# A change to a kernel

A Trainium2 kernel in Tile for eight cores. Each change is traced through the code before it is run; then its result is given, and at the end why.

## The inputs

From the reference program:

~~~python
kernel_name = 'mk_macaron_d1_jaxref_r8_261d13'
~~~

The reference program's inputs, by name, type and shape, before any split over the cores:

~~~text
L0_attn_resid: bfloat16 [4, 1024, 128]
L0_attn_W_Q: bfloat16 [128, 16, 64]
L0_attn_W_K: bfloat16 [128, 16, 64]
L0_attn_W_V: bfloat16 [128, 16, 64]
L0_attn_W_out: bfloat16 [64, 16, 128]
L0_attn_b_out: bfloat16 [128]
L0_ffn_wqkv: bfloat16 [2, 128, 1536]
L0_ffn_q_scale: bfloat16 [2, 64]
L0_ffn_k_scale: bfloat16 [2, 64]
L0_ffn_wo: bfloat16 [2, 512, 128]
L0_ffn_ln_g: bfloat16 [2, 128]
L0_ffn_ln_b: bfloat16 [2, 128]
L0_ffn_w1: bfloat16 [2, 128, 682]
L0_ffn_b1: bfloat16 [2, 682]
L0_ffn_w2: bfloat16 [2, 341, 128]
L0_ffn_b2: bfloat16 [2, 128]
~~~

## The kernel

This version passes the check below. Parts that the changes do not touch are left out, as marked.

~~~python
import math
import numpy as np
import ml_dtypes
import concourse.bass as bass
import concourse.tile as tile
from concourse import mybir
from concourse.replica_groups import get_cc_xor_peer_info
from concourse.libnrt import (
    get_dma_mask_from_physical,
    logical_to_physical_core_id,
    CoreAddress,
)
BF = mybir.dt.bfloat16
F32 = mybir.dt.float32
AF = mybir.ActivationFunctionType
OP = mybir.AluOpType
ET = mybir.EngineType
T = 580
OFF = 444
HEADS = 8
CHUNKS = [(0, 324), (324, 256)]
TILES = [(0, 68, 0, 68)] + [(4 + 64 * (m - 1), 128, 4 + 64 * m, 64) for m in range(1, 9)]
BLOCKS = [(0, 68)] + [(68 + 128 * i, 128) for i in range(4)]
HT = [(0, 128), (128, 128), (256, 85)]
def input_shard_spec():
    return {}
def _tables():
    half = np.arange(0, 64, 2, dtype=np.float64)
    inv = 1.0 / 10000.0 ** (half / 64)
    t = np.arange(T, dtype=np.float64)
    fr = t[None, :] * inv[:, None]
    base = (half + 0.4 * 64) / (1.4 * 64)
    power = (t - 288) / 32.0
    sc = base[:, None] ** power[None, :]
    c, s = np.cos(fr), np.sin(fr)
    tab = np.stack([c * sc, s * sc, c / sc, s / sc], 0)
    tab = np.tile(tab[:, None], (1, 4, 1, 1)).reshape(4, 128, T)
    return np.ascontiguousarray(tab.transpose(1, 0, 2)).astype(np.float32)
class K:
    def __init__(self, tc, ins, outs):
        self.tc, self.nc, self.ins, self.outs = tc, tc.nc, ins, outs
def kernel(tc, ins, outs):
    nc = tc.nc
    A = lambda n: ins[n]
# ... lines 45 to 47 left out
    with ExitStack() as st:
        cp = st.enter_context(tc.tile_pool(name="const", bufs=1))
        wk = st.enter_context(tc.tile_pool(name="work", bufs=2))
        ps = st.enter_context(tc.tile_pool(name="psum", bufs=1, space=bass.MemoryType.PSUM))
        TSET = {AF.Ln: "natural_log_exp_and_others", AF.Exp: "natural_log_exp_and_others",
                AF.Gelu: "gelu_and_others"}
        tstate = {"set": None, "pre": None, "users": []}
        def nosync(inst, to, why):
            tc.add_manual_dep(
                inst.ins,
                to.ins.name,
                mybir.DependencyInfo(
                    mybir.DependencyClass.NoSync, mybir.DependencyReason.DATA
                ),
                reason=why,
            )
        def actf(dst, src, func, **kw):
            ts = TSET.get(func)
            if ts is not None and ts != tstate["set"]:
                pre = nc.scalar.preload_act_table_set(ts)
                for u in tstate["users"]:
                    nosync(pre, u, "activation table order")
                if tstate["pre"] is not None:
                    nosync(pre, tstate["pre"], "activation table order")
                tstate.update(set=ts, pre=pre, users=[])
            i = nc.scalar.activation(dst, src, func, **kw)
            if ts is not None:
                nosync(i, tstate["pre"], "activation table order")
                tstate["users"].append(i)
            return i
        pid = nc.partition_id()
# ... lines 79 to 81 left out
        def const_np(eng, arr, name):
            d = nc.inline_tensor(arr.astype(ml_dtypes.bfloat16), name=name)
            t = cp.tile(list(arr.shape), BF, name=name + "_sb")
            eng.dma_start(out=t[:], in_=d[tuple(slice(None) for _ in arr.shape)])
            return t
        eye = np.eye(128)
        p = np.arange(128)
        blk = (p[:, None] // 32 == p[None, :] // 32).astype(np.float64)
        c64 = np.arange(64)
        band = ((c64[None, :] <= p[:, None]) & (p[:, None] <= 64 + c64[None, :])).astype(np.float64)
        band = (band - 1.0) * 1e30
        c68 = np.arange(68)
        band0 = np.zeros((128, 68))
        band0[:68] = (p[:68, None] <= c68[None, :]) & (c68[None, :] - p[:68, None] <= 64)
        band0 = (band0 - 1.0) * 1e30
        tri = (p[:, None] <= p[None, :]).astype(np.float64)
        allc = np.concatenate(
            [eye, eye - 1.0 / 128, np.full((128, 128), 1.0 / 128), blk, tri, band, band0], 1
        )
        xt = cp.tile([128, 5, 128], BF, name="xt")
        rf = resid[:, :, :].rearrange("b s d -> (b s) d")
        nc.sync.dma_start(
            out=xt[:, 1:5, :],
            in_=rf[bass.ds(roff + 68, 512), :].rearrange("(b p) d -> p b d", p=128),
        )
        cc_ = const_np(nc.scalar, allc, "consts")
        nc.sync.dma_start(out=xt[0:68, 0, :], in_=rf[bass.ds(roff, 68), :])
        wqkv = cp.tile([128, 2, 1536], BF, name="wqkv")
        nc.scalar.dma_start(out=wqkv[:, 0, :], in_=A("L0_ffn_wqkv")[0, :, :])
        vec = cp.tile([128, 128], BF, name="vec")
        nc.vector.memset(vec[:], 0.0)
        nc.sync.dma_start(
            out=vec[0:4, 0:32], in_=A("L0_ffn_q_scale")[:, :].rearrange("l (h d) -> (l h) d", h=2)
        )
        nc.sync.dma_start(
            out=vec[4:8, 0:32], in_=A("L0_ffn_k_scale")[:, :].rearrange("l (h d) -> (l h) d", h=2)
        )
        tabd = nc.inline_tensor(_tables().astype(ml_dtypes.bfloat16), name="rotary_tables")
        tabs = cp.tile([128, 4, T], BF, name="tabs")
        nc.scalar.dma_start(out=tabs[:], in_=tabd[:, :, :])
        nc.sync.dma_start(out=vec[8:10, :], in_=A("L0_ffn_ln_g")[:, :])
        nc.sync.dma_start(out=vec[10:12, :], in_=A("L0_ffn_ln_b")[:, :])
        nc.sync.dma_start(out=vec[12:14, :], in_=A("L0_ffn_b2")[:, :])
        nc.sync.dma_start(out=vec[14:15, :], in_=A("L0_attn_b_out")[:].unsqueeze(0))
# ... lines 126 to 132 left out
        w1 = cp.tile([128, 2, 682], BF, name="w1")
        nc.scalar.dma_start(out=w1[:], in_=A("L0_ffn_w1")[:, :, :].rearrange("l d n -> d l n"))
        wo = cp.tile([128, 2, 4, 128], BF, name="wo")
# ... lines 136 to 138 left out
        w2 = cp.tile([128, 2, 3, 128], BF, name="w2")
# ... lines 140 to 146 left out
        )
        nc.sync.dma_start(out=wqkv[:, 1, :], in_=A("L0_ffn_wqkv")[1, :, :])
        wat = cp.tile([128, 3, 512], BF, name="wat")
        hoff = nc.snap(hf * 512)
        for i, nm in enumerate(("L0_attn_W_Q", "L0_attn_W_K", "L0_attn_W_V")):
            nc.sync.dma_start(
                out=wat[:, i, :],
                in_=A(nm)[:, :, :].rearrange("d h k -> d (h k)")[:, bass.ds(hoff, 512)],
            )
        wout = cp.tile([128, 4, 128], BF, name="wout")
        h8 = nc.snap(hf * 8)
        for j in range(2):
            nc.sync.dma_start(
                out=wout[64 * j : 64 * j + 64, :, :],
                in_=A("L0_attn_W_out")[:, bass.ds(h8, 8), :].rearrange(
# ... lines 162 to 164 left out
        IDN = cc_[:, 0:128]
        CEN = cc_[:, 128:256]
        ONE = cc_[:, 256:384]
        BLK = cc_[:, 384:512]
        TRI = cc_[:, 512:640]
        BAND = cc_[:, 640:704]
        BAND0 = cc_[:, 704:772]
        fc = cp.tile([128, 2], F32, name="fc")
        nc.vector.memset(fc[:, 0:1], 1e-5)
        nc.vector.memset(fc[:, 1:2], 0.5 * 17 * math.log(2.0))
        IHALF = cp.tile([128, 128], BF, name="ihalf")
        nc.vector.tensor_scalar_mul(IHALF[:], IDN, 0.5)
        def mm2(name="mm"):
            return ps.tile([128, 2, 512], F32, name=name, tag="mm", bufs=3)
        def sm1(name="sm"):
            return ps.tile([128, 512], F32, name=name, tag="sm", bufs=2)
        nc.vector.tensor_copy(
            vec[0:8, 32:128].rearrange("p (r d) -> p r d", r=3),
            vec[0:8, 0:32].unsqueeze(1).to_broadcast([8, 3, 32]),
        )
        vt = mm2()
        vtb = vt[:].rearrange("p a b -> p (a b)").bitcast(BF)
        nc.tensor.transpose(vtb[:, 0:128], vec[:], IDN)
        col = cp.tile([128, 32], F32, name="col")
        nc.vector.tensor_copy(col[:], vtb[:, 0:32])
        lbb = cp.tile([128, 2], BF, name="lbb")
        nc.vector.tensor_copy(lbb[:], vtb[:, 10:12])
        LG = lambda l: col[:, 8 + l : 9 + l]
        B2 = lambda l: col[:, 12 + l : 13 + l]
        BOUT = col[:, 14:15]
        def B1C(l, part, i):
            r = 24 + 2 * l + part if i == 2 else 16 + (l * 2 + part) * 2 + i
            return col[0 : HT[i][1], r : r + 1]
        wqk = cp.tile([128, 2, 2, 2, 2, 4, 32], BF, name="wqk")
# ... lines 199 to 206 left out
        w1f = cp.tile([128, 2, 682], BF, name="w1f")
        b1c = cp.tile([128, 2, 6], F32, name="b1c")
        w2h = cp.tile([128, 3, 128], BF, name="w2h")
        b2h = cp.tile([128, 1], F32, name="b2h")
        for l in range(2):
# ... lines 212 to 223 left out
            for part in range(2):
                for i, (o, n) in enumerate(HT):
                    c = part * 3 + i
                    nc.vector.tensor_tensor(
                        b1c[0:n, l, c : c + 1],
                        pb[0:n, 0, c : c + 1],
                        B1C(l, part, i),
                        OP.add,
                    )
        nc.vector.tensor_scalar_mul(w2h[:, 0:2, :], w2[:, 1, 0:2, :], 0.5)
        nc.vector.tensor_scalar_mul(w2h[0:85, 2, :], w2[0:85, 1, 2, :], 0.5)
        nc.vector.tensor_scalar_mul(b2h[:], B2(1), 0.5)
        tb = cp.tile([128, 2, 2, 2, 2, T], BF, name="tb")
        for l in range(2):
            for qk in range(2):
                g = 8.0 if qk == 0 else 1.0
                for half in range(2):
                    cs = col[:, 4 * qk + 2 * l + half : 1 + 4 * qk + 2 * l + half]
                    co = col[:, 4 * qk + 2 * l + 1 - half : 2 + 4 * qk + 2 * l - half]
                    nc.vector.tensor_scalar(
                        tb[:, l, qk, 0, half, :], tabs[:, 2 * qk, :], cs, g, OP.mult, OP.mult
                    )
                    nc.vector.tensor_scalar(
                        tb[:, l, qk, 1, half, :],
                        tabs[:, 2 * qk + 1, :],
                        co,
                        -g if half == 0 else g,
                        OP.mult,
                        OP.mult,
                    )
        vb = [cp.tile([128, 10, 8, 65], BF, name=f"vb{i}") for i in range(2)]
        for v in vb:
            nc.gpsimd.memset(v[:, :, :, 64:65], 1.0)
        NREC = 128
        recs = cp.tile([128, NREC, 8], F32, name="recs")
        nc.gpsimd.memset(recs[:], 1.0)
        recn = [0]
        def ln_T(src, dst, n):
            pt = mm2()
            nc.tensor.matmul(pt[:, 0, :n], lhsT=CEN, rhs=src, start=True, stop=True)
            sq = wk.tile([128, 512], BF, name="lnsq")
            actf(sq[:, :n], pt[:, 0, :n], AF.Square)
            nc.tensor.matmul(pt[:, 1, :n], lhsT=ONE, rhs=sq[:, :n], start=True, stop=True)
            lv = wk.tile([128, 512], F32, name="lnlv")
            actf(lv[:, :n], pt[:, 1, :n], AF.Ln, bias=fc[:, 0:1])
            rs = wk.tile([128, 512], F32, name="lnrs")
            actf(rs[:, :n], lv[:, :n], AF.Exp, scale=-0.5)
            nc.vector.tensor_tensor(dst, pt[:, 0, :n], rs[:, :n], OP.mult)
        def skew(S, X, c0, n):
            nc.vector.tensor_copy(S[0:64, c0 : c0 + n], X[0:64, c0 : c0 + n])
            nc.vector.tensor_copy(S[64:128, c0 + 1 : c0 + 1 + n], X[64:128, c0 : c0 + n])
        def newS(name):
            S = wk.tile([128, T + 2], BF, name=name, bufs=1)
            nc.gpsimd.memset(S[64:128, 0:1], 0.0)
            return S
        def attn_half(l, X, S, fi):
            raw = wk.tile([128, 2, 2, 2, T], BF, name="raw", tag="raw", bufs=1)
            sq = wk.tile([128, 2, 2, 2, T], BF, name="sq", tag="sq", bufs=1)
            lnb = wk.tile([128, 2, 2, 324], F32, name="lnb", bufs=1)
            rn = wk.tile([128, 2, 2, T], BF, name="rn", bufs=1)
            rot = wk.tile([128, 2, 2, 2, T], BF, name="rot", tag="rot", bufs=1)
            u = wk.tile([128, 2, 324], BF, name="u", bufs=2)
            X2 = wk.tile([128, T], BF, name="X2", bufs=1)
            S2 = newS("S2")
            v = vb[l]
            for ci, (c0, n) in enumerate(CHUNKS):
                cs = slice(c0, c0 + n)
                for qk in range(2):
                    for g in range(2):
                        pt = mm2()
                        for half in range(2):
                            nc.tensor.matmul(
                                pt[:, half, :n],
                                lhsT=wqk[:, l, qk, g, half, :, :].rearrange("p h d -> p (h d)"),
                                rhs=S[:, cs],
                                start=True,
                                stop=True,
                            )
                        actf(raw[:, qk, g, :, cs], pt[:, :, :n], AF.Copy)
                        if g == 0:
                            actf(sq[:, qk, g, :, cs], pt[:, :, :n], AF.Square)
                        else:
                            nc.gpsimd.tensor_tensor(
                                sq[:, qk, g, :, cs],
                                raw[:, qk, g, :, cs],
                                raw[:, qk, g, :, cs],
                                OP.mult,
                            )
                    pt = mm2()
                    for g in range(2):
                        for half in range(2):
                            nc.tensor.matmul(
                                pt[:, g, :n],
                                lhsT=BLK,
                                rhs=sq[:, qk, g, half, cs],
                                start=half == 0,
                                stop=half == 1,
                            )
                    actf(
                        lnb[:, qk, :, :n], pt[:, :, :n], AF.Ln, scale=float(2**17)
                    )
                    actf(
                        rn[:, qk, :, cs], lnb[:, qk, :, :n], AF.Exp, scale=-0.5, bias=fc[:, 1:2]
                    )
                    nc.vector.tensor_scalar_min(rn[:, qk, :, cs], rn[:, qk, :, cs], 1e12)
                    for g in range(2):
                        R = rot[:, qk, g, :, cs]
                        nc.vector.tensor_tensor(
                            R, raw[:, qk, g, :, cs], tb[:, l, qk, 0, :, cs], OP.mult
                        )
                        uu = wk.tile([128, 2, 324], BF, name="u", bufs=2)
                        for half in range(2):
                            nc.vector.tensor_tensor(
                                uu[:, half, :n],
                                raw[:, qk, g, 1 - half, cs],
                                tb[:, l, qk, 1, half, cs],
                                OP.mult,
                            )
                        nc.gpsimd.tensor_tensor(R, R, uu[:, :, :n], OP.add)
                        nc.vector.tensor_tensor(
                            R,
                            R,
                            rn[:, qk, g, cs].unsqueeze(1).to_broadcast([128, 2, n]),
                            OP.mult,
                        )
                for m in (0, 2, 4) if ci == 0 else (6, 8):
                    k0, nk, q0, nq = TILES[m]
                    pt = mm2()
                    nc.tensor.matmul(
                        pt[0:nk, 0, :],
                        lhsT=S[:, k0 : k0 + nk],
                        rhs=wqkv[:, l, 1024:1536],
                        start=True,
                        stop=True,
                    )
                    src = pt[0:nk, 0, :].rearrange("p (h d) -> p h d", h=8)
                    nc.vector.tensor_copy(v[0:nk, m, :, 0:64], src)
                if ci == 0:
                    nc.sync.dma_start(out=v[0:64, 1], in_=v[4:68, 0])
                    nc.sync.dma_start(out=v[64:128, 1:5:2], in_=v[0:64, 2:6:2])
                    nc.sync.dma_start(out=v[0:64, 3], in_=v[64:128, 2])
                else:
                    nc.sync.dma_start(out=v[0:64, 5:9:2], in_=v[64:128, 4:8:2])
                    nc.sync.dma_start(out=v[64:128, 5:9:2], in_=v[0:64, 6:10:2])
            for ci, (c0, n) in enumerate(CHUNKS):
                cs = slice(c0, c0 + n)
                tl = [m for m in range(9) if c0 <= TILES[m][2] < c0 + n]
                pbs = []
                for g in range(2):
                    scs = [mm2("sc") for _ in range(2)]
                    w0 = 68 if ci == 0 else 0
                    for h in range(4):
                        nc.tensor.matmul(
                            scs[h // 2][:, h % 2, w0 : w0 + 256].rearrange("p (w c) -> p w c", c=64),
                            lhsT=IDN,
                            rhs=BAND.unsqueeze(1).to_broadcast([128, 4, 64]),
                            start=True,
                            stop=False,
                            skip_group_check=True,
                        )
                        if ci == 0:
                            nc.tensor.matmul(
                                scs[h // 2][0:68, h % 2, 0:68],
                                lhsT=cc_[:, 0:68],
                                rhs=BAND0,
                                start=False,
                                stop=False,
                                skip_group_check=True,
                            )
                    for m in tl:
                        k0, nk, q0, nq = TILES[m]
                        o = q0 - c0
                        for half in range(2):
                            for h in range(4):
                                nc.tensor.matmul(
                                    scs[h // 2][0:nk, h % 2, o : o + nq],
                                    lhsT=rot[32 * h : 32 * h + 32, 1, g, half, k0 : k0 + nk],
                                    rhs=rot[32 * h : 32 * h + 32, 0, g, half, q0 : q0 + nq],
                                    start=False,
                                    stop=half == 1,
                                    skip_group_check=True,
                                    tile_position=(32 * h, 0),
                                )
                    pb = wk.tile([128, 4, 256], BF, name="pb", bufs=3)
                    pb0 = None
                    if ci == 0:
                        pb0 = wk.tile([68, 4, 68], BF, name="pb0", bufs=2)
                        for x in range(2):
                            actf(
                                pb0[:, 2 * x : 2 * x + 2, :], scs[x][0:68, :, 0:68], AF.Exp
                            )
                    for x in range(2):
                        actf(
                            pb[:, 2 * x : 2 * x + 2, :], scs[x][:, :, w0 : w0 + 256], AF.Exp
                        )
                    pbs.append((pb0, pb))
                zT = wk.tile([128, 4, 324], BF, name="zT", bufs=2)
                bl = [b for b in BLOCKS if c0 <= b[0] < c0 + n]
                for b0, nb in bl:
                    z = mm2("z")
                    ml = [m for m in tl if b0 <= TILES[m][2] < b0 + nb]
                    for g in range(2):
                        pb0, pb = pbs[g]
                        for h in range(4):
                            for m in ml:
                                k0, nk, q0, nq = TILES[m]
                                if m == 0:
                                    lh = pb0[0:68, h, :]
                                else:
                                    o = q0 - c0 - (68 if ci == 0 else 0)
                                    lh = pb[:, h, o : o + 64]
                                nc.tensor.matmul(
                                    z[q0 - b0 : q0 - b0 + nq, g, h * 65 : h * 65 + 65],
                                    lhsT=lh,
                                    rhs=v[0:nk, m, g * 4 + h, :],
                                    start=True,
                                    stop=True,
                                )
                    zv = z[0:nb, :, 0:260].rearrange("p g (h d) -> p g h d", h=4)
                    rc = recs[0:nb, recn[0], :].rearrange("p (g h) -> p g h", g=2)
                    recn[0] += 1
                    nc.vector.reciprocal(rc, zv[:, :, :, 64])
                    zn = wk.tile([128, 512], BF, name="zn", bufs=2)
                    for g in range(2):
                        nc.vector.tensor_tensor(
                            zn[0:nb, g * 256 : g * 256 + 256].rearrange("p (h d) -> p h d", h=4),
                            zv[:, g, :, 0:64],
                            rc[:, g, :].unsqueeze(2).to_broadcast([nb, 4, 64]),
                            OP.mult,
                        )
                    tp = sm1("tp")
                    tpb = tp[:].bitcast(BF)
                    for j in range(4):
                        nc.tensor.transpose(
                            tpb[:, j * 128 : j * 128 + nb],
                            zn[0:nb, j * 128 : j * 128 + 128],
                            cc_[0:nb, 0:nb],
                        )
                    nc.vector.tensor_copy(
                        zT[:, :, b0 - c0 : b0 - c0 + nb],
                        tpb[:, 0:512].rearrange("p (j c) -> p j c", j=4)[:, :, 0:nb],
                    )
                po = sm1("po")
                for j in range(4):
                    nc.tensor.matmul(
                        po[:, :n],
                        lhsT=wo[:, l, j, :],
                        rhs=zT[:, j, :n],
                        start=j == 0,
                        stop=j == 3,
                    )
                nc.vector.tensor_tensor(X2[:, cs], po[:, :n], X[:, cs], OP.add)
                skew(S2, X2, c0, n)
            return X2, S2
        def glu_act(l, S2):
            hn = wk.tile([128, T], BF, name="hn", bufs=1)
            for c0, n in CHUNKS:
                ln_T(S2[:, c0 : c0 + n], hn[:, c0 : c0 + n], n)
            act = wk.tile([128, 3, T], BF, name="act")
            for c0, n in CHUNKS:
                for i, (o, m) in enumerate(HT):
                    pt = mm2()
                    for part in range(2):
                        nc.tensor.matmul(
                            pt[0:m, part, :n],
                            lhsT=w1f[:, l, part * 341 + o : part * 341 + o + m],
                            rhs=hn[:, c0 : c0 + n],
                            start=True,
                            stop=True,
                        )
                    gl = wk.tile([128, 324], BF, name="gl", bufs=3)
                    actf(
                        gl[0:m, :n], pt[0:m, 1, :n], AF.Gelu, bias=b1c[0:m, l, 3 + i : 4 + i]
                    )
                    nc.vector.scalar_tensor_tensor(
                        act[0:m, i, c0 : c0 + n],
                        pt[0:m, 0, :n],
                        b1c[0:m, l, i : i + 1],
                        gl[0:m, :n],
                        OP.add,
                        OP.mult,
                    )
            return act
        def ffn(xT, fi, final):
            X = wk.tile([128, T], BF, name="X0", bufs=1)
            S = newS("S0")
# ... lines 510 to 512 left out
            X, S = attn_half(0, X, S, fi)
            act = glu_act(0, S)
            X3 = wk.tile([128, T], BF, name="X3", bufs=1)
# ... lines 516 to 530 left out
            X, S = attn_half(1, X3, S3, fi)
            act = glu_act(1, S)
            if not final:
                x1 = cp.tile([128, T], BF, name="x1")
# ... lines 535 to 554 left out
            y = cp.tile([128, 5, 128], BF, name="y")
# ... lines 556 to 574 left out
        b2row = cp.tile([128, 128], F32, name="b2row")
        b2m = cp.tile([128, 128], BF, name="b2m")
        nc.vector.tensor_copy(b2m[:], B2(1).to_broadcast([128, 128]))
        pt = mm2()
        nc.tensor.matmul(pt[:, 0, 0:128], lhsT=b2m[:], rhs=IHALF[:], start=True, stop=True)
        nc.vector.tensor_copy(b2row[:], pt[:, 0, 0:128])
        xT = cp.tile([128, T], BF, name="xT")
        tp = sm1("tp")
        tpb = tp[:].bitcast(BF)
        for bi, (b0, nb) in enumerate(BLOCKS):
            nc.tensor.transpose(tpb[:, b0 : b0 + nb], xt[0:nb, bi, :], cc_[0:nb, 0:nb])
        nc.vector.tensor_copy(xT[:], tpb[:, 0:T])
        xg = cp.tile([128, 1024], BF, name="xg")
        pr = cp.tile([128, T], BF, name="pr")
        yg = cp.tile([128, 8, 5, 128], BF, name="yg")
# ... lines 590 to 614 left out
        xn = cp.tile([128, 1024], BF, name="xn")
        for c in range(0, 1024, 512):
            ln_T(xg[:, c : c + 512], xn[:, c : c + 512], 512)
        QT = wk.tile([128, 4, 1024], BF, name="QT", tag="raw", bufs=1)
        KT = wk.tile([128, 4, 1024], BF, name="KT", tag="rot", bufs=1)
        va = wk.tile([128, 8, 8, 65], BF, name="va", tag="sq", bufs=1)
# ... lines 621 to 650 left out
        pp = cp.tile([128, 1024], BF, name="pp")
        for qc in range(2):
            znq = [wk.tile([128, 512], BF, name=f"znq{i}", bufs=1) for i in range(4)]
            for j in range(4):
                z = ps.tile([128, 2, 512], F32, name="zc", tag="mm", bufs=3)
                nk = 4 * qc + 4
                for kt in range(nk):
# ... lines 658 to 660 left out
                    sct = ps.tile([128, 2, 512], F32, name="scc", tag="mm", bufs=3)
# ... lines 662 to 669 left out
                    pe = wk.tile([128, 2, 512], BF, name="pe", bufs=4)
# ... lines 671 to 699 left out
            zT = wk.tile([128, 4, 512], BF, name="zTa", bufs=1)
# ... lines 701 to 732 left out
        own = cp.tile([128, T], F32, name="own")
# ... lines 734 to 736 left out
        x2T = cp.tile([128, T], BF, name="x2T")
# ... lines 738 to 779 left out
~~~

## The check

Each version is built for the chip and then run in the instruction-level simulator with its race detector on. The run must end, and the outputs must be finite and agree with the reference within bounds. A version can fail by a data race, a semaphore race, a deadlock, NaN or inf, wrong values, a read of memory that it has not written, or a refusal by the build. The simulator fills memory that was never written with NaN and refuses most reads of bytes that still belong to an earlier tile. Tile gives a tile its slot at its first write; tiles of one tag take their slots in the order in which the code first writes them, while other ready work may be reordered; a deadlock over slots is found when the kernel is built. The race detector takes semaphore waits and drains, with what follows from them, as order. Queue order serves between TensorE's matmuls and transposes, except in the row-tile case below; on another engine it does not order a compute instruction's write after an earlier compute instruction's read, whatever the distance. It also counts as data races, when nothing orders them, two engines on one PSUM bank and 32-partition quadrant, reads included; two matmuls from different row tiles of one tiling mode into one bank and quadrant; and two Pool instructions in which different Q7 cores both read or both write the same 16 partitions, the cores being counted from each operand's start partition. A wait on an engine's compute instruction covers its earlier compute instructions. Most reads of SBUF or PSUM bytes last written under another tensor's name are refused, padding included.

## Change 1, to the kernel above

~~~diff
--- before.py
+++ after.py
@@ -95,8 +95,17 @@
         band0[:68] = (p[:68, None] <= c68[None, :]) & (c68[None, :] - p[:68, None] <= 64)
         band0 = (band0 - 1.0) * 1e30
         tri = (p[:, None] <= p[None, :]).astype(np.float64)
+        mkl = np.zeros((128, 4, 128))
+        mkr = np.zeros((128, 4, 132))
+        for rr in range(4):
+            for h in range(4):
+                for k in range(32):
+                    mkl[32 * h + k, rr, 32 * rr + k] = 1.0
+                    mkr[32 * h + k, rr, 0:64] = band[32 * rr + k]
+                    mkr[32 * h + k, rr, 64:132] = band0[32 * rr + k]
         allc = np.concatenate(
-            [eye, eye - 1.0 / 128, np.full((128, 128), 1.0 / 128), blk, tri, band, band0], 1
+            [eye, eye - 1.0 / 128, np.full((128, 128), 1.0 / 128), blk, tri,
+             mkl.reshape(128, 512), mkr.reshape(128, 528)], 1
         )
         xt = cp.tile([128, 5, 128], BF, name="xt")
         rf = resid[:, :, :].rearrange("b s d -> (b s) d")
@@ -167,8 +176,8 @@
         ONE = cc_[:, 256:384]
         BLK = cc_[:, 384:512]
         TRI = cc_[:, 512:640]
-        BAND = cc_[:, 640:704]
-        BAND0 = cc_[:, 704:772]
+        MKL = cc_[:, 640:1152].rearrange("p (r c) -> p r c", r=4)
+        MKR = cc_[:, 1152:1680].rearrange("p (r c) -> p r c", r=4)
         fc = cp.tile([128, 2], F32, name="fc")
         nc.vector.memset(fc[:, 0:1], 1e-5)
         nc.vector.memset(fc[:, 1:2], 0.5 * 17 * math.log(2.0))
@@ -251,10 +260,12 @@
                         OP.mult,
                         OP.mult,
                     )
-        vb = [cp.tile([128, 10, 8, 65], BF, name=f"vb{i}") for i in range(2)]
-        for v in vb:
-            nc.gpsimd.memset(v[:, :, :, 64:65], 1.0)
-        NREC = 128
+        vb = [cp.tile([128, 10, 512], BF, name=f"vb{i}") for i in range(2)]
+        chk = cp.tile([16, 4, 324], F32, name="chk")
+        nc.vector.memset(chk[:], 1.0)
+        ONES64 = cp.tile([128, 64], BF, name="ones64")
+        nc.vector.memset(ONES64[:], 1.0)
+        NREC = 8
         recs = cp.tile([128, NREC, 8], F32, name="recs")
         nc.gpsimd.memset(recs[:], 1.0)
         recn = [0]
@@ -276,204 +287,191 @@
             S = wk.tile([128, T + 2], BF, name=name, bufs=1)
             nc.gpsimd.memset(S[64:128, 0:1], 0.0)
             return S
+        def qkv_chunk(l, S, ci, W):
+            raw, sq, lnb, rn, rot = W
+            v = vb[l]
+            c0, n = CHUNKS[ci]
+            cs = slice(c0, c0 + n)
+            for qk in range(2):
+                for g in range(2):
+                    pt = mm2()
+                    for half in range(2):
+                        nc.tensor.matmul(
+                            pt[:, half, :n],
+                            lhsT=wqk[:, l, qk, g, half, :, :].rearrange("p h d -> p (h d)"),
+                            rhs=S[:, cs],
+                            start=True,
+                            stop=True,
+                        )
+                    actf(raw[:, qk, g, :, cs], pt[:, :, :n], AF.Copy)
+                    if g == 0:
+                        actf(sq[:, qk, g, :, cs], pt[:, :, :n], AF.Square)
+                    else:
+                        nc.gpsimd.tensor_tensor(
+                            sq[:, qk, g, :, cs], raw[:, qk, g, :, cs], raw[:, qk, g, :, cs], OP.mult
+                        )
+                pt = mm2()
+                for g in range(2):
+                    for half in range(2):
+                        nc.tensor.matmul(
+                            pt[:, g, :n],
+                            lhsT=BLK,
+                            rhs=sq[:, qk, g, half, cs],
+                            start=half == 0,
+                            stop=half == 1,
+                        )
+                actf(lnb[:, qk, :, :n], pt[:, :, :n], AF.Ln, scale=float(2**17))
+                actf(rn[:, qk, :, cs], lnb[:, qk, :, :n], AF.Exp, scale=-0.5, bias=fc[:, 1:2])
+                nc.gpsimd.tensor_scalar_min(rn[:, qk, :, cs], rn[:, qk, :, cs], 1e12)
+                for g in range(2):
+                    R = rot[:, qk, g, :, cs]
+                    nc.vector.tensor_tensor(
+                        R, raw[:, qk, g, :, cs], tb[:, l, qk, 0, :, cs], OP.mult
+                    )
+                    uu = wk.tile([128, 2, 324], BF, name="u", bufs=4)
+                    for half in range(2):
+                        nc.vector.tensor_tensor(
+                            uu[:, half, :n],
+                            raw[:, qk, g, 1 - half, cs],
+                            tb[:, l, qk, 1, half, cs],
+                            OP.mult,
+                        )
+                    e = nc.vector if g == 0 else nc.gpsimd
+                    e.tensor_tensor(R, R, uu[:, :, :n], OP.add)
+                    nc.vector.tensor_tensor(
+                        R,
+                        R,
+                        rn[:, qk, g, cs].unsqueeze(1).to_broadcast([128, 2, n]),
+                        OP.mult,
+                    )
+            for m in (0, 2, 4) if ci == 0 else (6, 8):
+                k0, nk, q0, nq = TILES[m]
+                pt = mm2()
+                nc.tensor.matmul(
+                    pt[0:nk, 0, :],
+                    lhsT=S[:, k0 : k0 + nk],
+                    rhs=wqkv[:, l, 1024:1536],
+                    start=True,
+                    stop=True,
+                )
+                actf(v[0:nk, m, :], pt[0:nk, 0, :], AF.Copy)
+            if ci == 0:
+                nc.sync.dma_start(out=v[0:64, 1], in_=v[4:68, 0])
+                nc.sync.dma_start(out=v[64:128, 1:5:2], in_=v[0:64, 2:6:2])
+                nc.sync.dma_start(out=v[0:64, 3], in_=v[64:128, 2])
+            else:
+                nc.sync.dma_start(out=v[0:64, 5:9:2], in_=v[64:128, 4:8:2])
+                nc.sync.dma_start(out=v[64:128, 5:9:2], in_=v[0:64, 6:10:2])
+        def win_chunk(l, X, ci, W, X2, S2, fi):
+            rot = W[4]
+            v = vb[l]
+            c0, n = CHUNKS[ci]
+            cs = slice(c0, c0 + n)
+            tl = [m for m in range(9) if c0 <= TILES[m][2] < c0 + n]
+            w0 = 68 if ci == 0 else 0
+            pbs = []
+            for g in range(2):
+                scs = [mm2("sc") for _ in range(2)]
+                for rr in range(4):
+                    for h in range(4):
+                        nc.tensor.matmul(
+                            scs[h // 2][:, h % 2, w0 : w0 + 256].rearrange("p (w c) -> p w c", c=64),
+                            lhsT=MKL[32 * h : 32 * h + 32, rr, :],
+                            rhs=MKR[32 * h : 32 * h + 32, rr, 0:64]
+                            .unsqueeze(1)
+                            .to_broadcast([32, 4, 64]),
+                            start=rr == 0,
+                            stop=False,
+                            skip_group_check=True,
+                            tile_position=(32 * h, 0),
+                        )
+                if ci == 0:
+                    for rr in range(3):
+                        for h in range(4):
+                            nc.tensor.matmul(
+                                scs[h // 2][0:68, h % 2, 0:68],
+                                lhsT=MKL[32 * h : 32 * h + 32, rr, 0:68],
+                                rhs=MKR[32 * h : 32 * h + 32, rr, 64:132],
+                                start=False,
+                                stop=False,
+                                skip_group_check=True,
+                                tile_position=(32 * h, 0),
+                            )
+                for m in tl:
+                    k0, nk, q0, nq = TILES[m]
+                    o = q0 - c0
+                    for half in range(2):
+                        for h in range(4):
+                            nc.tensor.matmul(
+                                scs[h // 2][0:nk, h % 2, o : o + nq],
+                                lhsT=rot[32 * h : 32 * h + 32, 1, g, half, k0 : k0 + nk],
+                                rhs=rot[32 * h : 32 * h + 32, 0, g, half, q0 : q0 + nq],
+                                start=False,
+                                stop=half == 1,
+                                skip_group_check=True,
+                                tile_position=(32 * h, 0),
+                            )
+                pb = wk.tile([128, 4, 324], BF, name="pb", bufs=3)
+                for x in range(2):
+                    if ci == 0:
+                        actf(pb[0:68, 2 * x : 2 * x + 2, 0:68], scs[x][0:68, :, 0:68], AF.Exp)
+                    actf(
+                        pb[:, 2 * x : 2 * x + 2, w0 : w0 + 256], scs[x][:, :, w0 : w0 + 256], AF.Exp
+                    )
+                pbs.append(pb)
+            zT = wk.tile([128, 4, 324], BF, name="zT", bufs=2)
+            rc = wk.tile([128, 4, 324], F32, name="rc", bufs=2)
+            for j in range(4):
+                z = mm2("z")
+                pb = pbs[j // 2]
+                for m in tl:
+                    k0, nk, q0, nq = TILES[m]
+                    o = q0 - c0
+                    for x in range(2):
+                        h = 2 * j + x
+                        nc.tensor.matmul(
+                            z[64 * x : 64 * x + 64, 0, o : o + nq],
+                            lhsT=v[0:nk, m, h * 64 : h * 64 + 64],
+                            rhs=pb[0:nk, h % 4, o : o + nq],
+                            start=True,
+                            stop=True,
+                        )
+                for o, nn, nk in ((0, 68, 68), (68, 256, 128)) if ci == 0 else ((0, 256, 128),):
+                    for x in range(2):
+                        h = 2 * j + x
+                        nc.tensor.matmul(
+                            z[64 * x : 64 * x + 64, 1, o : o + nn],
+                            lhsT=ONES64[0:nk, :],
+                            rhs=pb[0:nk, h % 4, o : o + nn],
+                            start=True,
+                            stop=True,
+                        )
+                nc.vector.reciprocal(rc[:, j, :n], z[:, 1, :n])
+                nc.vector.tensor_tensor(zT[:, j, :n], z[:, 0, :n], rc[:, j, :n], OP.mult)
+            for x in range(2):
+                nc.sync.dma_start(
+                    out=chk[4 * (2 * fi + l) + 2 * ci + x : 4 * (2 * fi + l) + 2 * ci + x + 1, :, :n],
+                    in_=rc[64 * x : 64 * x + 1, :, :n],
+                )
+            po = sm1("po")
+            for j in range(4):
+                nc.tensor.matmul(
+                    po[:, :n], lhsT=wo[:, l, j, :], rhs=zT[:, j, :n], start=j == 0, stop=j == 3
+                )
+            nc.vector.tensor_tensor(X2[:, cs], po[:, :n], X[:, cs], OP.add)
+            skew(S2, X2, c0, n)
         def attn_half(l, X, S, fi):
             raw = wk.tile([128, 2, 2, 2, T], BF, name="raw", tag="raw", bufs=1)
             sq = wk.tile([128, 2, 2, 2, T], BF, name="sq", tag="sq", bufs=1)
             lnb = wk.tile([128, 2, 2, 324], F32, name="lnb", bufs=1)
             rn = wk.tile([128, 2, 2, T], BF, name="rn", bufs=1)
             rot = wk.tile([128, 2, 2, 2, T], BF, name="rot", tag="rot", bufs=1)
-            u = wk.tile([128, 2, 324], BF, name="u", bufs=2)
+            W = (raw, sq, lnb, rn, rot)
             X2 = wk.tile([128, T], BF, name="X2", bufs=1)
             S2 = newS("S2")
-            v = vb[l]
-            for ci, (c0, n) in enumerate(CHUNKS):
-                cs = slice(c0, c0 + n)
-                for qk in range(2):
-                    for g in range(2):
-                        pt = mm2()
-                        for half in range(2):
-                            nc.tensor.matmul(
-                                pt[:, half, :n],
-                                lhsT=wqk[:, l, qk, g, half, :, :].rearrange("p h d -> p (h d)"),
-                                rhs=S[:, cs],
-                                start=True,
-                                stop=True,
-                            )
-                        actf(raw[:, qk, g, :, cs], pt[:, :, :n], AF.Copy)
-                        if g == 0:
-                            actf(sq[:, qk, g, :, cs], pt[:, :, :n], AF.Square)
-                        else:
-                            nc.gpsimd.tensor_tensor(
-                                sq[:, qk, g, :, cs],
-                                raw[:, qk, g, :, cs],
-                                raw[:, qk, g, :, cs],
-                                OP.mult,
-                            )
-                    pt = mm2()
-                    for g in range(2):
-                        for half in range(2):
-                            nc.tensor.matmul(
-                                pt[:, g, :n],
-                                lhsT=BLK,
-                                rhs=sq[:, qk, g, half, cs],
-                                start=half == 0,
-                                stop=half == 1,
-                            )
-                    actf(
-                        lnb[:, qk, :, :n], pt[:, :, :n], AF.Ln, scale=float(2**17)
-                    )
-                    actf(
-                        rn[:, qk, :, cs], lnb[:, qk, :, :n], AF.Exp, scale=-0.5, bias=fc[:, 1:2]
-                    )
-                    nc.vector.tensor_scalar_min(rn[:, qk, :, cs], rn[:, qk, :, cs], 1e12)
-                    for g in range(2):
-                        R = rot[:, qk, g, :, cs]
-                        nc.vector.tensor_tensor(
-                            R, raw[:, qk, g, :, cs], tb[:, l, qk, 0, :, cs], OP.mult
-                        )
-                        uu = wk.tile([128, 2, 324], BF, name="u", bufs=2)
-                        for half in range(2):
-                            nc.vector.tensor_tensor(
-                                uu[:, half, :n],
-                                raw[:, qk, g, 1 - half, cs],
-                                tb[:, l, qk, 1, half, cs],
-                                OP.mult,
-                            )
-                        nc.gpsimd.tensor_tensor(R, R, uu[:, :, :n], OP.add)
-                        nc.vector.tensor_tensor(
-                            R,
-                            R,
-                            rn[:, qk, g, cs].unsqueeze(1).to_broadcast([128, 2, n]),
-                            OP.mult,
-                        )
-                for m in (0, 2, 4) if ci == 0 else (6, 8):
-                    k0, nk, q0, nq = TILES[m]
-                    pt = mm2()
-                    nc.tensor.matmul(
-                        pt[0:nk, 0, :],
-                        lhsT=S[:, k0 : k0 + nk],
-                        rhs=wqkv[:, l, 1024:1536],
-                        start=True,
-                        stop=True,
-                    )
-                    src = pt[0:nk, 0, :].rearrange("p (h d) -> p h d", h=8)
-                    nc.vector.tensor_copy(v[0:nk, m, :, 0:64], src)
-                if ci == 0:
-                    nc.sync.dma_start(out=v[0:64, 1], in_=v[4:68, 0])
-                    nc.sync.dma_start(out=v[64:128, 1:5:2], in_=v[0:64, 2:6:2])
-                    nc.sync.dma_start(out=v[0:64, 3], in_=v[64:128, 2])
-                else:
-                    nc.sync.dma_start(out=v[0:64, 5:9:2], in_=v[64:128, 4:8:2])
-                    nc.sync.dma_start(out=v[64:128, 5:9:2], in_=v[0:64, 6:10:2])
-            for ci, (c0, n) in enumerate(CHUNKS):
-                cs = slice(c0, c0 + n)
-                tl = [m for m in range(9) if c0 <= TILES[m][2] < c0 + n]
-                pbs = []
-                for g in range(2):
-                    scs = [mm2("sc") for _ in range(2)]
-                    w0 = 68 if ci == 0 else 0
-                    for h in range(4):
-                        nc.tensor.matmul(
-                            scs[h // 2][:, h % 2, w0 : w0 + 256].rearrange("p (w c) -> p w c", c=64),
-                            lhsT=IDN,
-                            rhs=BAND.unsqueeze(1).to_broadcast([128, 4, 64]),
-                            start=True,
-                            stop=False,
-                            skip_group_check=True,
-                        )
-                        if ci == 0:
-                            nc.tensor.matmul(
-                                scs[h // 2][0:68, h % 2, 0:68],
-                                lhsT=cc_[:, 0:68],
-                                rhs=BAND0,
-                                start=False,
-                                stop=False,
-                                skip_group_check=True,
-                            )
-                    for m in tl:
-                        k0, nk, q0, nq = TILES[m]
-                        o = q0 - c0
-                        for half in range(2):
-                            for h in range(4):
-                                nc.tensor.matmul(
-                                    scs[h // 2][0:nk, h % 2, o : o + nq],
-                                    lhsT=rot[32 * h : 32 * h + 32, 1, g, half, k0 : k0 + nk],
-                                    rhs=rot[32 * h : 32 * h + 32, 0, g, half, q0 : q0 + nq],
-                                    start=False,
-                                    stop=half == 1,
-                                    skip_group_check=True,
-                                    tile_position=(32 * h, 0),
-                                )
-                    pb = wk.tile([128, 4, 256], BF, name="pb", bufs=3)
-                    pb0 = None
-                    if ci == 0:
-                        pb0 = wk.tile([68, 4, 68], BF, name="pb0", bufs=2)
-                        for x in range(2):
-                            actf(
-                                pb0[:, 2 * x : 2 * x + 2, :], scs[x][0:68, :, 0:68], AF.Exp
-                            )
-                    for x in range(2):
-                        actf(
-                            pb[:, 2 * x : 2 * x + 2, :], scs[x][:, :, w0 : w0 + 256], AF.Exp
-                        )
-                    pbs.append((pb0, pb))
-                zT = wk.tile([128, 4, 324], BF, name="zT", bufs=2)
-                bl = [b for b in BLOCKS if c0 <= b[0] < c0 + n]
-                for b0, nb in bl:
-                    z = mm2("z")
-                    ml = [m for m in tl if b0 <= TILES[m][2] < b0 + nb]
-                    for g in range(2):
-                        pb0, pb = pbs[g]
-                        for h in range(4):
-                            for m in ml:
-                                k0, nk, q0, nq = TILES[m]
-                                if m == 0:
-                                    lh = pb0[0:68, h, :]
-                                else:
-                                    o = q0 - c0 - (68 if ci == 0 else 0)
-                                    lh = pb[:, h, o : o + 64]
-                                nc.tensor.matmul(
-                                    z[q0 - b0 : q0 - b0 + nq, g, h * 65 : h * 65 + 65],
-                                    lhsT=lh,
-                                    rhs=v[0:nk, m, g * 4 + h, :],
-                                    start=True,
-                                    stop=True,
-                                )
-                    zv = z[0:nb, :, 0:260].rearrange("p g (h d) -> p g h d", h=4)
-                    rc = recs[0:nb, recn[0], :].rearrange("p (g h) -> p g h", g=2)
-                    recn[0] += 1
-                    nc.vector.reciprocal(rc, zv[:, :, :, 64])
-                    zn = wk.tile([128, 512], BF, name="zn", bufs=2)
-                    for g in range(2):
-                        nc.vector.tensor_tensor(
-                            zn[0:nb, g * 256 : g * 256 + 256].rearrange("p (h d) -> p h d", h=4),
-                            zv[:, g, :, 0:64],
-                            rc[:, g, :].unsqueeze(2).to_broadcast([nb, 4, 64]),
-                            OP.mult,
-                        )
-                    tp = sm1("tp")
-                    tpb = tp[:].bitcast(BF)
-                    for j in range(4):
-                        nc.tensor.transpose(
-                            tpb[:, j * 128 : j * 128 + nb],
-                            zn[0:nb, j * 128 : j * 128 + 128],
-                            cc_[0:nb, 0:nb],
-                        )
-                    nc.vector.tensor_copy(
-                        zT[:, :, b0 - c0 : b0 - c0 + nb],
-                        tpb[:, 0:512].rearrange("p (j c) -> p j c", j=4)[:, :, 0:nb],
-                    )
-                po = sm1("po")
-                for j in range(4):
-                    nc.tensor.matmul(
-                        po[:, :n],
-                        lhsT=wo[:, l, j, :],
-                        rhs=zT[:, j, :n],
-                        start=j == 0,
-                        stop=j == 3,
-                    )
-                nc.vector.tensor_tensor(X2[:, cs], po[:, :n], X[:, cs], OP.add)
-                skew(S2, X2, c0, n)
+            for ci in range(2):
+                qkv_chunk(l, S, ci, W)
+                win_chunk(l, X, ci, W, X2, S2, fi)
             return X2, S2
         def glu_act(l, S2):
             hn = wk.tile([128, T], BF, name="hn", bufs=1)
~~~

### Trace

1. Hunks in order.
- `allc`: `band`, `band0` replaced by `mkl` (512 columns) and `mkr` (528); tile `consts_sb` grows.
- `BAND`, `BAND0` become `MKL`, `MKR`, views of `cc_`.
- `vb` becomes `[128, 10, 512]`; new `chk`, `ONES64`; `NREC` goes 128 to 8.
- `qkv_chunk`: first half of the old `attn_half`; tag `u` with 4 buffers, min moved to Pool, V copy moved to ScalarE.
- `win_chunk`: masks as four K=32 matmuls per bank, `pb` `[128,4,324]`, new F32 `rc` with `bufs=2`, transposed `z`, DMAs into `chk`; `pb0` and `zn` go.
- `attn_half` interleaves both per chunk.

2. Constants. Five blocks of 128 give 640; 640 + 512 = 1152; 1152 + 528 = 1680. Both views match, with 528 = 4 * 132. In `mkl[32 * h + k, rr, 32 * rr + k] = 1.0`, row 32rr+k of the output receives `band[32*rr+k]` and other rows zero, so four passes rebuild the whole band. For `band0`, `range(3)` covers rows 0 to 95 and 68 are needed. The values are right.

3. Do two row tiles meet in one bank? `scs[h // 2][:, h % 2, ...]` is a two-bank tile, so head h owns one bank. Mask and score matmuls for h both use `tile_position=(32 * h, 0)`. Heads 0, 1, 2, 3 write four different banks. No pair of row tiles shares one.

4. Are the accumulation flags right? `start=rr == 0` clears the bank's bits on all four quadrants while writing columns 68 to 323. The next three passes add. Columns 0 to 67 then receive `start=False` onto clear bits, so rr=0 overwrites and rr=1, 2 add. The Trainium skill's PSUM page states exactly this overwrite-where-clear rule. Score matmuls add afterwards; m=0 lands at 0:68, m=4 at 260:324. In chunk 1, m=5 lands at 0 and m=8 at 192:256. These sums are correct.

5. Does interleaving read `rot` or `v` too early? Chunk 0 uses m=0..4; m=4 has k0=196 and ends at 324, inside chunk 0. Chunk 1's m=5 reads keys 260 to 387, all written by then. V tiles 0, 2, 4 come from the projection, and 1, 3 from DMAs: `v[0:64, 1]` holds keys 4..67 and `v[64:128, 1]` keys 68..131. Tiles 5 and 7 are filled from 4, 6 and 8. Slot 9 is not read.

6. Is any unwritten part of `pb` read? For chunk 0, rows 0:68 of columns 0:68 and all rows of 68:324 are written. The m=0 reader and the first ones-matmul use nk=68; the rest use columns from 68. The unwritten corner is not touched. `z` bank 0 and bank 1 are covered over columns 0:n on both partition halves; each group is start and stop at once, and later clears affect bits, not data. `reciprocal` has one PSUM input and `tensor_tensor` takes one PSUM and one SBUF input, which is legal.

7. Slots of `mm`: three two-bank slots. The g=1 pair needs a slot of the g=0 pair, released after its exponentials, which write `pb` slots of which three exist for two live tiles. No cycle appears. PSUM totals 3*2 + 2 = 8 banks, unchanged. `chk` rows reach 4*3+2+1 = 15 of 16 if `fi` is 0 or 1; its callers are left out.

8. Pool: the min and the add take 128 partitions starting at 0, so each core keeps its own 16. PSUM is not an operand of either. The V copy from PSUM is on ScalarE, which may read PSUM. These close.

9. Is there room? SBUF grew: consts +1816, `vb` -320, `chk` +5184, `ones64` +128, `recs` -3840, `u` about +2600, `pb` +1632, `pb0` -1088, `zn` -2048, `rc` +10368. The net is about 14.4 KB per partition, so the total is worth forming. `chk` has 16 partitions but takes its bytes on all.

10. Const pool, padded to 32 bytes: xt 1280, consts 3360, wqkv 6144, vec 256, tabs 4640, w1 2752, wo 2048, w2 1536, wat 3072, wout 1024, fc 32, ihalf 256, col 128, lbb 32, wqk 4096, w1f 2752, b1c 64, w2h 768, b2h 32: 34272. Then tb 18560, vb 20480, chk 5184, ones64 128, recs 256: 78880. Then x1 1184, y 1280, b2row 512, b2m 256, xT 1184, xg 2048, pr 1184, yg 10240, xn 2048, pp 2048, own 2336, x2T 1184: 104384.

11. Work pool, times buffers: lnsq 2048, lnlv 4096, lnrs 4096, raw, sq and rot 9280 each (QT, va, KT share them): 38080. lnb 5184, rn 4640, X2 1184, S2 1184: 50272. u 4*1312 = 5248, pb 7776, zT 5184, rc 10368: 78848. hn 1184, act 6976, gl 2016, X0, S0, X3 3552: 92576. znq 4096, pe 8192, zTa 4096: 108960.

12. Sum: 104384 + 108960 = 213344 bytes. The Trainium skill's SBUF page gives 224 KiB less the 16 KiB descriptor scratch, about 208 KiB, or 212992 bytes. The printed tiles alone exceed it by 352. `S3`, passed to `attn_half(1, X3, S3, fi)`, is created on a left-out line (ffn is partly left out) and is not counted; a tile like S2 would add about 1184. All three pools stay open together in the one `ExitStack`, and tags keep separate slots, so nothing printed lets them overlap. Without padding the printed sum is about 212800, just under, and `S3` would carry it over. Before the change the same sum stood near 198.9 KB, with ample room, which is consistent with a version that passes.

13. Weighing. Masks, banks, slots, row tiles and data order close. The one fault is space: the double-buffered F32 `rc` and the full-width `chk` push the pools past the usable partition. It would be met when the kernel is built, before anything runs. The margin is narrow and the limit is given as approximate, so some doubt remains; the forecast is a refusal by the build for lack of SBUF.

Verdict before the run: the build refuses it (chance of passing: 27 in 100).

### Result

The version was refused by the build.

~~~text
ValueError: Not enough space for pool "work" with 107.5625 kb per partition, max_allocated=0 in MemoryType.SB. There was 105.90625 kb per partition left
Pool allocated at kernel.py:63
~~~

## Trying a fix

Step 12 found the shortage; its 108960 plus 1184, likely `S3`, is the message's 107.5625 kb for `work`. The 105.90625 kb left falls 1696 bytes short. The repair must free that; `rc`, 5184 bytes per buffer, can lose its second buffer without changing its data.

~~~diff
--- before.py
+++ after.py
@@ -421,5 +421,5 @@
                 pbs.append(pb)
             zT = wk.tile([128, 4, 324], BF, name="zT", bufs=2)
-            rc = wk.tile([128, 4, 324], F32, name="rc", bufs=2)
+            rc = wk.tile([128, 4, 324], F32, name="rc", bufs=1)
             for j in range(4):
                 z = mm2("z")
~~~

The `work` pool falls to 104960 bytes, 102.5 kb, leaving 3488 bytes. The next chunk's first `reciprocal` now waits for the two `chk` DMAs that read the previous `rc`. Those DMAs need only results written earlier, so no slot cycle should arise. The remaining risk is a second fault hidden by the early refusal, such as one in the left-out lines that use `recs`. Chance of passing: 83 in 100.

The patched version passed the check.

The run confirms that one `rc` buffer frees enough room and that no hidden fault or slot cycle fails the check; the patched version was not run on a chip. The patch cures the fault and gives up the overlap of one chunk's `rc` writes with the previous chunk's `chk` DMAs. The share given to `S3` rests on a left-out line. `chk`, 5184 bytes for 16 partitions, is another place to save.

## Why change 1 failed

The rule is that all SBUF pools open together share one partition's usable bytes, about 208 KiB by the Trainium skill's SBUF page, and each tag whose tiles are placed without `offset=` counts its padded size times its `bufs`, however few partitions its tile has. Before the change nothing but the smaller sum protected these lines: the printed tiles came to about 14400 bytes less per partition.

On a chip. The build refuses this version, so no program exists and nothing reaches a chip.

The trace in hindsight. Steps 9 to 12 decided it, and they hold. Step 12's allowance for `S3`, "about 1184", rested on a left-out line, and the message bears out the resulting total for `work`, 110144, to the byte. Step 10's 104384 and the message's 105.90625 kb left add up to 160 bytes less than 212992, so that much lies outside the printed tiles.

The refusal settles step 13's doubt over the limit and the margin: the shortage is larger than the 352 bytes found from the printed tiles alone. The refused build never reached the simulator, so it did not test what steps 2 to 8 close about values, order and unwritten reads. The patched version keeps the lines that they argue from, apart from the second buffer of `rc`, and passed.

To carry over. When a change adds multi-buffered F32 tiles or a tile on few partitions, add up every open SBUF pool per partition, each tag padded and times its `bufs`, and leave room for tiles whose creation is not shown.
